# A change to a kernel

A Trainium2 kernel in Tile for eight cores. Each change is traced through the code before it is run; then its result is given, and at the end why.

## The inputs

From the reference program:

~~~python
kernel_name = 'mk_rec_standalone_d1_rec_r8_9c35a6'
_drawn_inputs = setup_float32
def setup_float32(seed: int=0):
    np.random.seed(seed)
    _w = jnp.asarray
    def _rec_inputs():
        import jax
        import jax.numpy as jnp
        _rk = jax.random.key(0)
        r_goods = -6.35064e-05 + 0.99983 * jax.random.normal(jax.random.fold_in(_rk, 1), (2048, 200, 32), jnp.float32)
        r_candidate_ad = -0.00499425 + 1.0058 * jax.random.normal(jax.random.fold_in(_rk, 2), (2048, 32), jnp.float32)
        return (r_goods, r_candidate_ad)
    r_goods, r_candidate_ad = _rec_inputs()
    def _L0_rec_setup():
        import jax, jax.numpy as jnp
        import numpy as np
        B, N, K = (1024, 200, 32)
        HID = 36
        IN_DIM = K * (K + 2)
        key = jax.random.key(0)
        ks = jax.random.split(key, 4)
        candidate_ad = jax.random.normal(ks[0], (B, K), dtype=jnp.float32)
        goods = jax.random.normal(ks[1], (B, N, K), dtype=jnp.float32)
        W1 = jax.random.normal(ks[2], (IN_DIM, HID), dtype=jnp.float32) * (1.0 / np.sqrt(IN_DIM))
        b1 = jnp.zeros((HID,), dtype=jnp.float32)
        W2 = jax.random.normal(ks[3], (HID, 1), dtype=jnp.float32) * (1.0 / np.sqrt(HID))
        b2 = jnp.zeros((1,), dtype=jnp.float32)
        return {'candidate_ad': candidate_ad, 'goods': goods, 'W1': W1, 'b1': b1, 'W2': W2, 'b2': b2}
    _L0_rec_all = _L0_rec_setup()
    _L0_rec_in = {k: v for k, v in _L0_rec_all.items() if k in ('W1', 'b1', 'W2', 'b2')}
    del _L0_rec_all
    return {'r_goods': r_goods, 'r_candidate_ad': r_candidate_ad, 'L0_rec_W1': _L0_rec_in['W1'], 'L0_rec_b1': _L0_rec_in['b1'], 'L0_rec_W2': _L0_rec_in['W2'], 'L0_rec_b2': _L0_rec_in['b2']}
def setup_float32(seed=0):
    import zlib
    import numpy as np
    out = dict(_drawn_inputs(seed))
    spreads = {'L0_rec_b1': (0.0, 0.352)}
    factors = {}
    for name, (base, spread) in spreads.items():
        noise = np.random.default_rng([zlib.crc32(name.encode()), seed]).standard_normal(out[name].shape)
        drawn = base * np.exp(spread * noise) if base else spread * noise
        out[name] = jnp.asarray(drawn.astype(out[name].dtype))
    for name, factor in factors.items():
        out[name] = (out[name] * factor).astype(out[name].dtype)
    return out
def setup_inputs():
    return {k: jnp.asarray(v).astype(jnp.bfloat16) for k, v in setup_float32(0).items()}
~~~

## The kernel

This version passes the check below.

~~~python
from concourse import mybir
import concourse.bass as bass
BF = mybir.dt.bfloat16
F32 = mybir.dt.float32
ACTF = mybir.ActivationFunctionType
ALU = mybir.AluOpType
ONES2 = 1.0019378662109375
def input_shard_spec():
    a = ("core_a", "core_b", "hbm")
    return {"r_goods": (a, None, None), "r_candidate_ad": (a, None)}
NT = 22
NG = 8
NA = 4
DG = 4
BATCHES = [(0, 5), (5, 10), (10, 15), (15, 20), (20, 22)]
def kernel(tc, ins, outs):
    nc = tc.nc
    goods = ins["r_goods"]
    ad = ins["r_candidate_ad"]
    W1, b1, W2, b2 = (ins["L0_rec_" + s] for s in ("W1", "b1", "W2", "b2"))
    out = outs[0]
    def dram(ap, off, dims):
        return bass.AP(tensor=ap.tensor, offset=ap.offset + off, ap=dims)
    gf = goods[:, :, :]
    with tc.sbuf_pool(name="sb", bufs=1) as sb, \
            tc.psum_pool(name="ps", bufs=1) as ps, tc.psum_pool(name="pp", bufs=3) as pp:
        L = sb.tile([96, NT, 800], BF, name="L")
        L25 = sb.tile([100, 66, 256], BF, name="L25")
        G = [sb.tile([97, 800], BF, name=f"G{i}") for i in range(NG)]
        BD = sb.tile([97, 88, 128], BF, name="BD")
        Dsb = sb.tile([96, 88, 36], BF, name="Dsb")
        Waug = sb.tile([33, 1152], BF, name="Waug")
        Whj = sb.tile([33, 36, 32], BF, name="Whj")
        Wk = sb.tile([33, 36], BF, name="Wk")
        adl = sb.tile([32, 256], BF, name="adl")
        adT = sb.tile([33, 264], BF, name="adT")
        bsb = sb.tile([22, 4, 128], BF, name="bsb")
        w2c = sb.tile([108, 1], BF, name="w2c")
        W2BD = sb.tile([108, 3], BF, name="W2BD")
        b2b = sb.tile([100, 1], BF, name="b2b")
        b2f = sb.tile([100, 1], F32, name="b2f")
        A = [sb.tile([108, 828], BF, name=f"A{i}") for i in range(NA)]
        mask1 = sb.tile([100, 4], BF, name="mask1")
        SI = sb.tile([128, 4, 32], BF, name="SI")
        w_sb = sb.tile([100, 66, 8], BF, name="w_sb")
        Wm = sb.tile([100, 66, 8, 4], BF, name="Wm")
        Y = sb.tile([128, 4, 264], BF, name="Y")
        R = sb.tile([128, 64], BF, name="R")
        every = sb.tile([128, 8, 64], BF, name="every")
        dum = sb.tile([1, 1], F32, name="dum")
        wps = ps.tile([128, 512], F32, name="wps")
        ops = ps.tile([128, 512], F32, name="ops")
        def load_L(t0, t1):
            if t0 == 0:
                nc.sync.dma_start(out=L[64:96, 0, :], in_=dram(gf, 0, [[800, 32], [1, 800]]))
            else:
                nc.sync.dma_start(out=L[:, t0:t1, :], in_=dram(gf, (12 * t0 - 8) * 6400, [[800, 96], [76800, t1 - t0], [1, 800]]))
        def load_L25(t0, t1):
            c0, c1 = max(3 * t0, 2), 3 * t1
            nc.sync.dma_start(out=L25[:, c0:c1, :], in_=dram(gf, (4 * c0 - 8) * 6400, [[256, 100], [25600, c1 - c0], [1, 256]]))
        w1f = W1[:, :]
        with tc.manual_schedule():
            nc.scalar.dma_start(out=Waug[0:32, :], in_=dram(w1f, 64 * 36, [[1152, 32], [1, 1152]]))
            nc.sync.dma_start(out=adl[:].rearrange("p (a i) -> p a i", a=8), in_=ad.rearrange("(a p) i -> p a i", p=32))
            nc.sync.dma_start(out=Waug[32:33, :], in_=dram(w1f, 32 * 36, [[1152, 1], [1, 1152]]))
            nc.scalar.dma_start(out=Wk[0:32, :], in_=W1[0:32, :])
            nc.sync.dma_start(out=Wk[32:33, :], in_=b1.rearrange("(o h) -> o h", o=1))
            load_L(0, 1)
            load_L(1, 3)
            load_L(3, 6)
            nc.gpsimd.memset(dum[:], 0.0)
            nc.vector.memset(bsb[:], 0.0)
            nc.gpsimd.memset(adT[0:32, 0:8], 0.0)
            nc.gpsimd.memset(adT[32:33, :].bitcast(F32), ONES2)
            nc.scalar.activation(dum[:], dum[:], ACTF.Sigmoid)
            nc.vector.memset(G[0][0:64, :].bitcast(F32), 0.0)
            for i in range(2):
                nc.vector.memset(G[i][96:97, :].bitcast(F32), ONES2)
            nc.gpsimd.memset(BD[0:96, 0:4 * DG, :].bitcast(F32), 0.0)
            for i in range(2, NG):
                nc.gpsimd.memset(G[i][96:97, :].bitcast(F32), ONES2)
            nc.gpsimd.memset(BD[0:96, 4 * DG:, :].bitcast(F32), 0.0)
            nc.vector.transpose(adT[0:32, 8:264], adl[:])
            wj = Waug[:].rearrange("p (j h) -> p h j", h=36)
            nc.vector.tensor_copy(Whj[:, 0:20, :], wj[:, 0:20, :])
            nc.scalar.activation(Whj[:, 20:36, :], wj[:, 20:36, :], ACTF.Identity)
            adk = adT[:].rearrange("p (t c) -> p c t", c=12)
            for k in range(4):
                for q in range(3):
                    c = 36 * (3 * k + q)
                    nc.tensor.matmul(wps[0:22, c:c + 36], adk[:, 4 * q + k, :], Wk[:], start=True, stop=True)
            nc.vector.tensor_copy(bsb[:, :, 0:108], wps[0:22, 0:432].rearrange("p (k c) -> p k c", k=4))
            load_L(6, 10)
            nc.sync.dma_start(out=BD[96:97, :, :].rearrange("p (t k) c -> p t k c", k=4), in_=bsb[:])
            adq = adT[:].rearrange("p (t q k) -> p q t k", q=3, k=4)
            Dv = Dsb[:].rearrange("p g h -> p h g")
            def newP():
                return pp.tile([128, 4, 256], F32, name="P")
            for h0 in range(0, 36, 10):
                m = min(10, 36 - h0)
                P = newP()
                Pf = P[:].rearrange("p (a b) c -> p a (b c)", a=2)
                for i in range(m):
                    for q in range(3):
                        nc.tensor.matmul(Pf[32 * q:32 * q + 32, i // 5, (i % 5) * 88:(i % 5) * 88 + 88], Whj[:, h0 + i, :], adq[:, q], start=True, stop=True)
                for a in range(2):
                    mm = min(5, m - 5 * a)
                    if mm <= 0:
                        continue
                    nc.scalar.activation(Dv[:, h0 + 5 * a:h0 + 5 * a + mm, :], Pf[0:96, a, 0:88 * mm].rearrange("p (h g) -> p h g", g=88), ACTF.Identity)
            def diag(t0, t1, engs):
                for q in range(3):
                    o = BD[32 * q:32 * q + 32, 4 * t0:4 * t1, 36 * q:36 * q + 36].bitcast(F32)
                    i = Dsb[32 * q:32 * q + 32, 4 * t0:4 * t1, :].bitcast(F32)
                    if engs[q] is nc.scalar:
                        nc.scalar.activation(o, i, ACTF.Copy)
                    else:
                        engs[q].tensor_copy(o, i)
            def tr(T):
                g = G[T % NG]
                if T == 0:
                    nc.vector.transpose(g[64:96, :], L[64:96, 0, :])
                else:
                    nc.vector.transpose(g[0:96, :], L[:, T, :])
            def mm1(T):
                P = newP()
                g = G[T % NG][:].rearrange("p (nn k ng) -> p k ng nn", k=4, ng=8)
                for k in range(4):
                    nc.tensor.matmul(P[:, k, 0:200], BD[:, 4 * T + k, :], g[:, k], start=True, stop=True)
                a = A[T % NA]
                nc.scalar.activation(a[:, 0:800].rearrange("p (nn k n) -> p k nn n", nn=8, k=4),
                                     P[0:108, :, 0:200].rearrange("p k (n nn) -> p k nn n", nn=8), ACTF.Sigmoid)
            def mm2(T, bi):
                t0, _ = BATCHES[bi]
                a = A[T % NA]
                base = (bi % 2) * 256 + (T - t0) * 24
                wv = wps[:, base:base + 24].rearrange("p (q nn) -> p nn q", nn=8)
                for nn in range(8):
                    nc.tensor.matmul(wv[:, nn, :], a[:, nn * 100:nn * 100 + 128], W2BD[:], start=True, stop=True)
            def evac_w(bi, last=False):
                t0, t1 = BATCHES[bi]
                n = 24 * (t1 - t0)
                c0, c1 = 3 * t0, 3 * t1
                base = (bi % 2) * 256
                m = 8 * (c1 - c0)
                wo = Wm[:, c0:c1].rearrange("p c n k -> p (c n) k")
                mk = mask1[:].unsqueeze(1).to_broadcast([100, m, 4])
                if last:
                    nc.vector.scalar_tensor_tensor(out=wo, in0=wps[0:100, base:base + n].unsqueeze(2).to_broadcast([100, m, 4]),
                                                   scalar=b2f[:, 0:1], in1=mk, op0=ALU.add, op1=ALU.mult)
                    return
                nc.scalar.activation(w_sb[:, c0:c1, :], wps[0:100, base:base + n].rearrange("p (c n) -> p c n", n=8), ACTF.Identity, bias=b2f[:, 0:1])
                nc.gpsimd.tensor_tensor(out=wo, in0=w_sb[:, c0:c1, :].rearrange("p c n -> p (c n)").unsqueeze(2).to_broadcast([100, m, 4]),
                                        in1=mk, op=ALU.mult)
            def mm3(bi):
                t0, t1 = BATCHES[bi]
                c0, c1 = 3 * t0, 3 * t1
                base = (bi % 2) * 256
                for c in range(max(c0, 2), c1):
                    o = ops[:, base + 16 * (c - c0):base + 16 * (c - c0) + 16]
                    for hf in range(2):
                        nc.tensor.matmul(o, L25[:, c, 128 * hf:128 * hf + 128],
                                         Wm[:, c, 4 * hf:4 * hf + 4, :].rearrange("p n k -> p (n k)"), start=(hf == 0), stop=(hf == 1))
                a0 = max(c0, 2)
                nc.vector.tensor_copy(Y[:, :, 4 * a0:4 * c1].rearrange("p n (c k) -> p c n k", k=4),
                                      ops[:, base + 16 * (a0 - c0):base + 16 * (c1 - c0)].rearrange("p (c n k) -> p c n k", n=4, k=4))
            for T in range(4):
                tr(T)
            diag(0, DG, [nc.scalar, nc.vector, nc.gpsimd])
            diag(DG, 10, [nc.gpsimd] * 3)
            diag(10, NT, [nc.gpsimd] * 3)
            nc.sync.dma_start(out=w2c[:], in_=dram(W2[:, :], 0, [[0, 3], [1, 36], [1, 1]]))
            nc.sync.dma_start(out=b2b[:], in_=dram(b2[:], 0, [[0, 100], [1, 1]]))
            nc.gpsimd.affine_select(out=W2BD[:], in_=w2c[:].to_broadcast([108, 3]), pattern=[[-36, 3]], compare_op=ALU.is_ge, fill=0.0, base=0, channel_multiplier=1)
            nc.gpsimd.affine_select(out=W2BD[:], in_=W2BD[:], pattern=[[36, 3]], compare_op=ALU.is_ge, fill=0.0, base=35, channel_multiplier=-1)
            for i in range(NA):
                nc.gpsimd.memset(A[i][:, 800:828], 0.0)
            nc.gpsimd.memset(mask1[:], 1.0)
            nc.gpsimd.affine_select(out=mask1[:], in_=mask1[:], pattern=[[-25, 4]], compare_op=ALU.is_ge, fill=0.0, base=0, channel_multiplier=1)
            nc.gpsimd.affine_select(out=mask1[:], in_=mask1[:], pattern=[[25, 4]], compare_op=ALU.is_ge, fill=0.0, base=24, channel_multiplier=-1)
            nc.gpsimd.tensor_copy(b2f[:], b2b[:])
            nc.gpsimd.memset(SI[:], 0.0)
            nc.gpsimd.affine_select(out=SI[:], in_=SI[:], pattern=[[-32, 4], [-1, 32]], compare_op=ALU.not_equal, fill=1.0, base=0, channel_multiplier=1)
            load_L(10, 14)
            load_L25(0, 5)
            load_L(14, 18)
            load_L25(5, 10)
            load_L(18, 22)
            for b in BATCHES[2:]:
                load_L25(*b)
            batch_of = {t: i for i, b in enumerate(BATCHES) for t in range(*b)}
            end_of = {b[1] - 1: i for i, b in enumerate(BATCHES)}
            pend = []
            for s in range(NT + 2):
                if 4 <= s + 4 < NT:
                    tr(s + 4)
                if s < NT:
                    mm1(s)
                T = s - 2
                if pend and pend[0][0] == s:
                    mm3(pend.pop(0)[1])
                if T >= 0:
                    mm2(T, batch_of[T])
                    if T in end_of:
                        bi = end_of[T]
                        evac_w(bi, last=bi == len(BATCHES) - 1)
                        pend.append((s + 3, bi))
            for _, bi in pend:
                mm3(bi)
            Yv = Y[:, :, 8:264].rearrange("p n (b t) -> p n t b", t=2)
            for hf in range(2):
                for n in range(4):
                    nc.tensor.matmul(wps[:, 256 + 32 * hf:256 + 32 * hf + 32], Yv[:, n, hf, :], SI[:, n, :], start=(n == 0), stop=(n == 3))
            nc.vector.tensor_copy(R[:], wps[:, 256:320])
        with tc.collective(replica_groups=[list(range(8))], shared_outs=[every[:]], sems=1) as cc:
            (recv,) = cc.sems
            cc.remote_dma_broadcast_einops(every[:], R[:], remote_sem=recv, repeat="R p f -> S p R f")
            cc.wait_inc(recv, 16, acquire=[every[:]])
        nc.sync.dma_start(out=out[:, :].flatten().rearrange("(r p f) -> p r f", r=8, p=128), in_=every[:])
~~~

## The check

Each version is built for the chip and then run in the instruction-level simulator with its race detector on. The run must end, and the outputs must be finite and agree with the reference within bounds. A version can fail by a data race, a semaphore race, a deadlock, NaN or inf, wrong values, a read of memory that it has not written, or a refusal by the build. The simulator fills memory that was never written with NaN and refuses most reads of bytes that still belong to an earlier tile. Tile gives a tile its slot at its first write; tiles of one tag take their slots in the order in which the code first writes them, while other ready work may be reordered; a deadlock over slots is found when the kernel is built.

## Change 1, to the kernel above

~~~diff
--- before.py
+++ after.py
@@ -11,8 +11,8 @@
 NT = 22
 NG = 8
 NA = 4
-DG = 4
-BATCHES = [(0, 5), (5, 10), (10, 15), (15, 20), (20, 22)]
+DG = 2
+BATCHES = [(0, 5), (5, 10), (10, 15), (15, 19), (19, 21), (21, 22)]
 def kernel(tc, ins, outs):
     nc = tc.nc
     goods = ins["r_goods"]
@@ -26,14 +26,14 @@
             tc.psum_pool(name="ps", bufs=1) as ps, tc.psum_pool(name="pp", bufs=3) as pp:
         L = sb.tile([96, NT, 800], BF, name="L")
         L25 = sb.tile([100, 66, 256], BF, name="L25")
-        G = [sb.tile([97, 800], BF, name=f"G{i}") for i in range(NG)]
-        BD = sb.tile([97, 88, 128], BF, name="BD")
+        G = [sb.tile([128, 800], BF, name=f"G{i}") for i in range(NG)]
+        BD = sb.tile([128, 88, 128], BF, name="BD")
         Dsb = sb.tile([96, 88, 36], BF, name="Dsb")
         Waug = sb.tile([33, 1152], BF, name="Waug")
-        Whj = sb.tile([33, 36, 32], BF, name="Whj")
+        Whj = sb.tile([128, 36, 32], BF, name="Whj")
         Wk = sb.tile([33, 36], BF, name="Wk")
         adl = sb.tile([32, 256], BF, name="adl")
-        adT = sb.tile([33, 264], BF, name="adT")
+        adT = sb.tile([128, 264], BF, name="adT")
         bsb = sb.tile([22, 4, 128], BF, name="bsb")
         w2c = sb.tile([108, 1], BF, name="w2c")
         W2BD = sb.tile([108, 3], BF, name="W2BD")
@@ -47,6 +47,7 @@
         Y = sb.tile([128, 4, 264], BF, name="Y")
         R = sb.tile([128, 64], BF, name="R")
         every = sb.tile([128, 8, 64], BF, name="every")
+        Z = sb.tile([128, 512], BF, name="Z")
         dum = sb.tile([1, 1], F32, name="dum")
         wps = ps.tile([128, 512], F32, name="wps")
         ops = ps.tile([128, 512], F32, name="ops")
@@ -68,30 +69,44 @@
             load_L(0, 1)
             load_L(1, 3)
             load_L(3, 6)
+            nc.vector.memset(Z[:].bitcast(F32), 0.0)
             nc.gpsimd.memset(dum[:], 0.0)
-            nc.vector.memset(bsb[:], 0.0)
+            nc.gpsimd.memset(adT[32:128, :].bitcast(F32), 0.0)
             nc.gpsimd.memset(adT[0:32, 0:8], 0.0)
             nc.gpsimd.memset(adT[32:33, :].bitcast(F32), ONES2)
+            nc.vector.memset(Whj[32:64].bitcast(F32), 0.0)
+            nc.vector.memset(Whj[64:128].bitcast(F32), 0.0)
             nc.scalar.activation(dum[:], dum[:], ACTF.Sigmoid)
-            nc.vector.memset(G[0][0:64, :].bitcast(F32), 0.0)
-            for i in range(2):
-                nc.vector.memset(G[i][96:97, :].bitcast(F32), ONES2)
-            nc.gpsimd.memset(BD[0:96, 0:4 * DG, :].bitcast(F32), 0.0)
-            for i in range(2, NG):
-                nc.gpsimd.memset(G[i][96:97, :].bitcast(F32), ONES2)
-            nc.gpsimd.memset(BD[0:96, 4 * DG:, :].bitcast(F32), 0.0)
+            nc.gpsimd.memset(BD[:, 0:16, :].bitcast(F32), 0.0)
+            nc.gpsimd.memset(G[0][0:64, :].bitcast(F32), 0.0)
+            for i in range(NA):
+                nc.gpsimd.memset(A[i][:, 800:828], 0.0)
+            nc.gpsimd.memset(BD[:, 16:, :].bitcast(F32), 0.0)
+            for i in range(4, NG):
+                nc.gpsimd.memset(G[i][96:128, :].bitcast(F32), ONES2)
+            def dummies(n, w):
+                for _ in range(n):
+                    nc.tensor.matmul(ops[:, 0:w], Z[:, 0:128], Z[:, 0:w], start=True, stop=True)
+            dummies(5, 512)
             nc.vector.transpose(adT[0:32, 8:264], adl[:])
+            nc.vector.memset(bsb[:], 0.0)
             wj = Waug[:].rearrange("p (j h) -> p h j", h=36)
-            nc.vector.tensor_copy(Whj[:, 0:20, :], wj[:, 0:20, :])
-            nc.scalar.activation(Whj[:, 20:36, :], wj[:, 20:36, :], ACTF.Identity)
-            adk = adT[:].rearrange("p (t c) -> p c t", c=12)
+            nc.vector.tensor_copy(Whj[0:33, 0:20, :], wj[:, 0:20, :])
+            nc.scalar.activation(Whj[0:33, 20:36, :], wj[:, 20:36, :], ACTF.Identity)
+            adk = adT[0:33].rearrange("p (t c) -> p c t", c=12)
             for k in range(4):
                 for q in range(3):
                     c = 36 * (3 * k + q)
                     nc.tensor.matmul(wps[0:22, c:c + 36], adk[:, 4 * q + k, :], Wk[:], start=True, stop=True)
             nc.vector.tensor_copy(bsb[:, :, 0:108], wps[0:22, 0:432].rearrange("p (k c) -> p k c", k=4))
-            load_L(6, 10)
-            nc.sync.dma_start(out=BD[96:97, :, :].rearrange("p (t k) c -> p t k c", k=4), in_=bsb[:])
+            for i in range(4):
+                nc.vector.memset(G[i][96:128, :].bitcast(F32), ONES2)
+            def bias_dma(t0, t1):
+                nc.sync.dma_start(out=BD[96:97, 4 * t0:4 * t1, :].rearrange("p (t k) c -> p t k c", k=4), in_=bsb[t0:t1])
+            load_L(6, 8)
+            bias_dma(0, 4)
+            load_L(8, 10)
+            bias_dma(4, NT)
             adq = adT[:].rearrange("p (t q k) -> p q t k", q=3, k=4)
             Dv = Dsb[:].rearrange("p g h -> p h g")
             def newP():
@@ -100,14 +115,20 @@
                 m = min(10, 36 - h0)
                 P = newP()
                 Pf = P[:].rearrange("p (a b) c -> p a (b c)", a=2)
-                for i in range(m):
-                    for q in range(3):
-                        nc.tensor.matmul(Pf[32 * q:32 * q + 32, i // 5, (i % 5) * 88:(i % 5) * 88 + 88], Whj[:, h0 + i, :], adq[:, q], start=True, stop=True)
                 for a in range(2):
                     mm = min(5, m - 5 * a)
                     if mm <= 0:
                         continue
-                    nc.scalar.activation(Dv[:, h0 + 5 * a:h0 + 5 * a + mm, :], Pf[0:96, a, 0:88 * mm].rearrange("p (h g) -> p h g", g=88), ACTF.Identity)
+                    hb = h0 + 5 * a
+                    for i in range(mm):
+                        for q in range(3):
+                            nc.tensor.matmul(Pf[32 * q:32 * q + 32, a, i * 88:i * 88 + 88], Whj[:, hb + i, :], adq[:, q], start=True, stop=True)
+                    i_ = Pf[0:96, a, 0:88 * mm].rearrange("p (h g) -> p h g", g=88)
+                    if hb in (10, 25):
+                        nc.vector.tensor_copy(Dv[:, hb:hb + mm, :], i_)
+                    else:
+                        nc.scalar.activation(Dv[:, hb:hb + mm, :], i_, ACTF.Identity)
+            dummies(6, 256)
             def diag(t0, t1, engs):
                 for q in range(3):
                     o = BD[32 * q:32 * q + 32, 4 * t0:4 * t1, 36 * q:36 * q + 36].bitcast(F32)
@@ -161,20 +182,25 @@
                     for hf in range(2):
                         nc.tensor.matmul(o, L25[:, c, 128 * hf:128 * hf + 128],
                                          Wm[:, c, 4 * hf:4 * hf + 4, :].rearrange("p n k -> p (n k)"), start=(hf == 0), stop=(hf == 1))
+            def evac_y(bi):
+                t0, t1 = BATCHES[bi]
+                c0, c1 = 3 * t0, 3 * t1
+                base = (bi % 2) * 256
                 a0 = max(c0, 2)
                 nc.vector.tensor_copy(Y[:, :, 4 * a0:4 * c1].rearrange("p n (c k) -> p c n k", k=4),
                                       ops[:, base + 16 * (a0 - c0):base + 16 * (c1 - c0)].rearrange("p (c n k) -> p c n k", n=4, k=4))
-            for T in range(4):
-                tr(T)
-            diag(0, DG, [nc.scalar, nc.vector, nc.gpsimd])
-            diag(DG, 10, [nc.gpsimd] * 3)
-            diag(10, NT, [nc.gpsimd] * 3)
+            tr(0)
+            tr(1)
+            diag(0, DG, [nc.scalar, nc.vector, nc.vector])
+            tr(2)
+            tr(3)
+            diag(DG, 6, [nc.gpsimd] * 3)
+            diag(6, 12, [nc.gpsimd] * 3)
+            diag(12, NT, [nc.gpsimd] * 3)
             nc.sync.dma_start(out=w2c[:], in_=dram(W2[:, :], 0, [[0, 3], [1, 36], [1, 1]]))
             nc.sync.dma_start(out=b2b[:], in_=dram(b2[:], 0, [[0, 100], [1, 1]]))
             nc.gpsimd.affine_select(out=W2BD[:], in_=w2c[:].to_broadcast([108, 3]), pattern=[[-36, 3]], compare_op=ALU.is_ge, fill=0.0, base=0, channel_multiplier=1)
             nc.gpsimd.affine_select(out=W2BD[:], in_=W2BD[:], pattern=[[36, 3]], compare_op=ALU.is_ge, fill=0.0, base=35, channel_multiplier=-1)
-            for i in range(NA):
-                nc.gpsimd.memset(A[i][:, 800:828], 0.0)
             nc.gpsimd.memset(mask1[:], 1.0)
             nc.gpsimd.affine_select(out=mask1[:], in_=mask1[:], pattern=[[-25, 4]], compare_op=ALU.is_ge, fill=0.0, base=0, channel_multiplier=1)
             nc.gpsimd.affine_select(out=mask1[:], in_=mask1[:], pattern=[[25, 4]], compare_op=ALU.is_ge, fill=0.0, base=24, channel_multiplier=-1)
@@ -191,6 +217,8 @@
             batch_of = {t: i for i, b in enumerate(BATCHES) for t in range(*b)}
             end_of = {b[1] - 1: i for i, b in enumerate(BATCHES)}
             pend = []
+            ypend = []
+            nb = len(BATCHES)
             for s in range(NT + 2):
                 if 4 <= s + 4 < NT:
                     tr(s + 4)
@@ -198,15 +226,29 @@
                     mm1(s)
                 T = s - 2
                 if pend and pend[0][0] == s:
-                    mm3(pend.pop(0)[1])
+                    bi = pend.pop(0)[1]
+                    mm3(bi)
+                    ypend.append((s + 4, bi))
+                if ypend and ypend[0][0] == s:
+                    evac_y(ypend.pop(0)[1])
                 if T >= 0:
                     mm2(T, batch_of[T])
                     if T in end_of:
                         bi = end_of[T]
-                        evac_w(bi, last=bi == len(BATCHES) - 1)
-                        pend.append((s + 3, bi))
-            for _, bi in pend:
-                mm3(bi)
+                        if bi >= nb - 2:
+                            for _, y in ypend:
+                                evac_y(y)
+                            ypend = []
+                            for _, y in pend:
+                                mm3(y)
+                                evac_y(y)
+                            pend = []
+                        evac_w(bi, last=bi >= nb - 2)
+                        if bi >= nb - 2:
+                            mm3(bi)
+                            evac_y(bi)
+                        else:
+                            pend.append((s + 3, bi))
             Yv = Y[:, :, 8:264].rearrange("p n (b t) -> p n t b", t=2)
             for hf in range(2):
                 for n in range(4):
~~~

### Trace

1. The diff, hunk by hunk.
 - `DG` goes from 4 to 2, and BATCHES becomes six entries ending (15,19), (19,21), (21,22).
 - `G`, `BD`, `Whj` and `adT` grow to 128 partitions.
 - New `Z` [128,512] BF, 1024 bytes a partition.
 - Memsets are reordered and widened: `Z`, `adT[32:128]`, `Whj[32:64]`, `Whj[64:128]`, `BD` in two column ranges, `G`, and `A` moved up. `dummies` matmuls write `ops`. The `bsb` memset moves, the bias DMA splits in two, and load_L(6,10) splits.
 - The D stage is regrouped per bank half `a`, with two evacuations moved to the Vector engine, then six dummies.
 - `evac_y` is split out of mm3, and the transposes and diag are reordered.
 - The main loop gains `ypend` and a flush for the last two batches.

2. Is every byte of the wider operands written before it is read? For `Whj`, the memsets cover partitions 32..127 and the copies to `Whj[0:33, 0:20]` and `Whj[0:33, 20:36]` cover 0..32, rewriting row 32 after the zero. For `adT`, columns 0..7 of rows 0..31 come from a memset and 8..263 from the transpose. Rows 32..127 are zeroed, then row 32 gets ONES2, whose fp32 bits are two bf16 1.0 values. Rows 33..127 are zero in both matmul operands, so the sum is that of 33 rows. `adk = adT[0:33]` keeps K=33 against `Wk`.

3. `BD` and `G` with K=128. `BD[:, 0:16, :]` and `BD[:, 16:, :]` together cover 88 column groups on 128 partitions. Bias row 96 is written later by bias_dma(0,4), groups 0..15, and bias_dma(4,22), groups 16..87. Rows 97..127 stay zero. `G[i][96:128]` is ONES2 for i in 0..3 (Vector) and 4..7 (GpSimd). Rows 0..95 come from `tr`, and for G[0] from the 0:64 memset plus the 64:96 transpose. Zero times 1.0 adds nothing, and no NaN enters.

4. Partition starts. `Whj[32:64]`, `Whj[64:128]` and `G[i][96:128]` are 32, 64 and 32 partitions. `nc.gpsimd.memset(adT[32:128, :].bitcast(F32), 0.0)` starts at 32 and spans 96. Could the build refuse that span? The code splits the Vector memsets of the same rows at 64 but not this GpSimd one. The Trainium skill does not say that a span from partition 32 is limited; it describes each Q7 core serving its own 16 partitions. This remains an open risk without a printed line that settles it. The bitcast width is legal: 264 bf16 is 132 words.

5. Two GpSimd writes to `adT` row 32: zero, then ONES2. Partition 32 belongs to core 2 in both, and Tile tracks the overlap as well. The order holds.

6. Bias path. `bsb` is memset on Vector after the `adT` transpose and before the copy of `wps[0:22, 0:432]` into columns 0..107; columns 108..127 stay zero. bias_dma reads `bsb[0:4]` and `bsb[4:22]` after that copy. Both are plain DMAs with 4 and 18 outer rows: 4·4·128 = 2048 and 18·4·128 = 9216 elements on each side. Counts agree.

7. Dummies. `Z` is fully memset as 256 words before. `ops[:, 0:512]` is 2048 bytes, exactly one bank. Every dummy has start and stop true and writes zeros. The first real use of `ops` is mm3, starting each chunk with `start=(hf == 0)`. Both operands have 128 partitions, so nothing breaks.

8. D stage. For h0=0, hb is 0 and 5; for 10, hb is 10 and 15; for 20, hb is 20 and 25; for 30, mm is 5 then 1, hb 30 and 35. All 36 columns are evacuated. Half `a` of P is 2·256·4 = 2048 bytes, one bank, so matmuls of a=1 while the reader is on a=0 touch different banks. Within a bank, the readers wait on the matmuls through Tile's tracking. hb=10 and hb=25 go to Vector, which may read PSUM and write bf16 to SBUF. The Vector and Scalar writes to `Dsb` name disjoint elements.

9. Could the P slots cycle? Four D tiles then 22 mm1 tiles share three slots of two banks; with `wps` and `ops` that makes eight banks. The D tile evacuations by Vector sit after the `bsb` copy, which waits on earlier PE matmuls. They precede the vector diag, which needs all 36 columns of `Dsb`. mm1(0) waits for diag(0,2), which comes earlier on its engines. No engine waits on a later entry of its own queue.

10. Diag coverage: (0,2), (2,6), (6,12), (12,22), all 22 tiles. The Vector order is tr(0), tr(1), diag, tr(2), tr(3), then tr(s+4) from T=4. tr(8) reuses G[0] at s=4, after mm1(0) is issued, and Tile orders the WAR. load_L ranges 0-1, 1-3, 3-6, 6-8, 8-10, 10-14, 14-18, 18-22 leave no gap.

11. Loop by hand. Ends are T=4, 9, 14, 18, 20, 21.
 - s=6: evac_w(0), pend (9,0). s=9: mm3(0), ypend (13,0). s=11: evac_w(1), pend (14,1). s=13: evac_y(0).
 - s=14: mm3(1) at base 256, ypend (18,1). s=16: evac_w(2), pend (19,2). s=18: evac_y(1). s=19: mm3(2) at base 0, ypend (23,2). s=20: evac_w(3), pend (23,3).
 - s=22: T=20, bi=4: evac_y(2), mm3(3), evac_y(3), evac_w(4), mm3(4), evac_y(4).
 - s=23: both lists empty; mm2(21), evac_w(5), mm3(5), evac_y(5).
 Every batch has mm3 and evac_y once, and no due entry is missed.

12. Is an `ops` half overwritten while its result is still waiting? mm3(2), base 0, follows evac_y(0); mm3(3), base 256, follows evac_y(1); mm3(4) follows evac_y(2); mm3(5) follows evac_y(3). An mm3 into one half with `start` clears has_written bits of the whole bank, and the Trainium skill's PSUM page says only bits are cleared, not data. Each chunk's two matmuls are adjacent, so no open group loses its bits. The delayed half survives.

13. `wps` halves. Batch 4 (base 0, 48 columns) starts at T=19, s=21, after evac_w(2) at s=16. Batch 5 (base 256) starts at s=23, after evac_w(3). The final matmuls write 256..319 after evac_w(5) reads 256..279. Same-bank PE and reader pairs are serialised by Tile. The last path for batches 4 and 5 uses one PSUM tensor, `mk` and a scalar from SBUF, so the limit of one PSUM input holds. `b2f` and `mask1` are written long before.

14. Y columns: c from 2 to 65 gives 8..263 in full. L25 loads (0,5), (5,10), (10,15), (15,19), (19,21), (21,22) cover the chunks. The `A` tail memset precedes the first mm2, and mm1 writes only 0..799.

15. No fault follows from the printed lines. The riskiest new accesses are the 128-row matmuls, closed by the `BD[:, ...]` zeros and `G[i][96:128]` memsets, and the delayed evac_y, closed by the flush at `bi >= nb - 2`. The residual doubt is a build refusal of the 96-partition memset from partition 32. The forecast is a pass.

Verdict before the run: it passes the check (chance of passing: 72 in 100).

### Result

The version was refused by the build.

~~~text
AssertionError: Memset output 0 (adT_119) accesses 96 partitions starting at partition 32; an SBUF/PSUM operand of a non-DMA instruction must start at partition 0 (up to 128 partitions), 64 (up to 64) or 32 or 96 (up to 32)
~~~

## Trying a fix

Step 4 left this open. The message's `adT` access is `nc.gpsimd.memset(adT[32:128, :].bitcast(F32), 0.0)`: 96 partitions from 32, where at most 32 may be named. The repair must zero the same rows in legal spans, 32:64 and 64:128, as `Whj` already does.

~~~diff
--- before.py
+++ after.py
@@ -72,5 +72,6 @@
             nc.vector.memset(Z[:].bitcast(F32), 0.0)
             nc.gpsimd.memset(dum[:], 0.0)
-            nc.gpsimd.memset(adT[32:128, :].bitcast(F32), 0.0)
+            nc.gpsimd.memset(adT[32:64, :].bitcast(F32), 0.0)
+            nc.gpsimd.memset(adT[64:128, :].bitcast(F32), 0.0)
             nc.gpsimd.memset(adT[0:32, 0:8], 0.0)
             nc.gpsimd.memset(adT[32:33, :].bitcast(F32), ONES2)
~~~

Rows 32 to 63 and 64 to 127 are now named by 32 and 64 partitions, both within the message's limits, and `ONES2` still overwrites row 32 afterwards. The other compute operands start at 0, 32, 64 or 96 with legal spans; `bsb[4:22]` is read by a DMA. One extra memset needs no space. The main risk is a second fault in the reordered stages or the K=128 matmuls, hidden by the refusal. Chance of passing: 86 in 100.

The patched version passed the check.

The run confirms that the refusal is gone and that no second fault stood behind it for this check; the patched version was not run on a chip. The patch cures the fault: the same 96 rows are zeroed before `ONES2` goes to row 32. It gives up no part of the change and costs one more GpSimd instruction. No other printed compute operand needs the same mending.

## Why change 1 failed

The rule that decides the case is the build's: an operand of a non-DMA instruction may cover up to 128 partitions from 0, up to 64 from 64, and up to 32 from 32 or 96. It is applied before any question of ordering or values arises. Before the change `adT` had 33 partitions, and its widest memset from partition 32 was `adT[32:33, :]`, a single partition; growing the tile and zeroing all the added rows in one instruction removed that protection.

On a chip. The build refuses this version, so no program exists and nothing reaches a chip.

The trace in hindsight. Step 4 quoted the exact memset, counted its 96 partitions, asked whether the build could refuse the span, and then left it "an open risk". Step 15 forecast a pass over that open question.

The printed code carried the clue that the step itself noticed: the same rows of `Whj` are zeroed by `Whj[32:64]` and `Whj[64:128]`, two instructions where one would do if 96 partitions from 32 were legal. Every other compute operand from partition 32 in the changed kernel, such as `Dsb[32 * q:32 * q + 32, ...]` at q=1, spans at most 32. Nothing printed gave a reason to let GpSimd take a span that the Vector memsets avoid.

Step 5 places partition 32 on core 2 in both writes. Cores are counted from the operand's start partition, so for operands starting at 32 that row falls to the first core in both. Its conclusion of one core for both still stands, and it holds in the patched version, where `adT[32:64, :]` also starts at 32.

To carry over. When a change widens a tile's partition range, check the start and count of each SBUF or PSUM operand of every non-DMA instruction: it must start at partition 0, 32, 64 or 96, with at most 128 partitions from 0, 64 from 64, and 32 from 32 or 96, whichever engine runs it.
